# Modulated deformable convolution block with group normalisation, followed by a second layer

A Trainium2 kernel in raw Bass, and a series of changes to it. Each change is traced through the code, then its result is given.

The first layer works through each image in four steps of sixteen rows. In each step the tensor engine forms value projections, depthwise outputs and the output projection in the two banks of `ps_bg`, and forms offsets and masks in `ps_xy` and `ps_m`. The scalar engine normalises the loaded `win` and `tri`, empties the value and depthwise banks with `keep_values` and `keep_depthwise`, and builds the interpolation hats. The vector engine combines hats and masks into 25 shift weights, multiplies them with `val`, and adds the projection to the residual. Counting semaphores such as `bg_full`, `bg_free`, `pj_full` and `pj_added` order the engines, and work for the next step is issued inside the current one.

## The inputs

The reference program's inputs, by name, type and shape:

~~~text
x: float32 [8, 64, 64, 256]
L0_conv_dw_w: float32 [3, 3, 1, 256]
L0_conv_dw_b: float32 [256]
L0_conv_om_w: float32 [256, 864]
L0_conv_om_b: float32 [864]
L0_conv_vp_w: float32 [256, 256]
L0_conv_vp_b: float32 [256]
L0_conv_op_w: float32 [256, 256]
L1_conv_kernel: float32 [3, 3, 256, 256]
L1_conv_bias: float32 [256]
~~~

## The kernel

This version passes the check below. Parts that the changes do not touch are left out, as marked.

~~~python
from contextlib import ExitStack
import concourse.bass as bass
import numpy as np
from concourse import mybir
F32 = mybir.dt.float32
BF16 = mybir.dt.bfloat16
ALU = mybir.AluOpType
ACT = mybir.ActivationFunctionType
AX_X = mybir.AxisListType.X
P = 128
H = W = 64
HW = H * W
C = 256
CH = C // P
G, GC = 32, 8
TAPS = 9
Q = P // G
QR = H // Q
SR = 4
STEPS = QR // SR
TOK = SR * W
WR = SR + 4
VR, VW = QR + 4, W + 4
D5 = 5
SHIFTS = D5 * D5
C_PE = 6
PBUF = 4
DW_UNITS = 4
V_UNITS = GC // 2
BG_IMG = STEPS * DW_UNITS + (STEPS + 1) * V_UNITS
GROUP = C // 32
KROWS, CB = 3 * 32, P // 32
FARTHEST = H - 1
EPS = 1e-5
def at_least(eng, sem, value):
    if not isinstance(value, int) or value > 0:
        eng.wait_ge(sem, value)
def bg_before(n, j):
    return n * BG_IMG + (0 if j == 0 else j * (DW_UNITS + V_UNITS) + V_UNITS)
def row_groups(j):
    return [0, 1] if j == 0 else [j + 1]
def shares(count, part, parts):
    return range(count * part // parts, count * (part + 1) // parts)
def layer0_stats(nc, x, consts, tables, NI):
    with ExitStack() as ctx:
        sb = lambda name, shape, dt=F32: ctx.enter_context(nc.sbuf_tensor(name, shape, dt))
        sem = lambda name: ctx.enter_context(nc.semaphore(name))
# ... lines 48 to 54 left out
        with nc.Block() as block:
            @block.sync
            def _(sp):
                def image(n):
                    for h in range(CH):
                        at_least(sp, half_summed[h], n)
                        src = x[bass.ds(n, 1)].rearrange("n (h p) t -> (n h) p t", p=P)
                        sp.dma_start(xt[:, h, :], src[h]).then_inc(x_loaded[h], 16)
# ... lines 63 to 66 left out
            def _(dve):
                def image(n):
                    for h in range(CH):
                        dve.wait_ge(x_loaded[h], (n + 1) * 16)
                        if h == 0:
                            at_least(dve, kept, n)
                        for i in range(HW // 512):
                            last = nc.vector.bn_stats(bs[:, h, i, :], xt[:, h, 512 * i:512 * i + 512])
# ... lines 75 to 90 left out
def group_tables(nc, mv, consts, tables, NI, u):
    NS = NI * CH
    with ExitStack() as ctx:
        sb = lambda name, shape, dt=F32: ctx.enter_context(nc.sbuf_tensor(name, shape, dt))
        sem = lambda name: ctx.enter_context(nc.semaphore(name))
        mean = sb(u + "mean", [P, NS])
        var = sb(u + "var", [P, NS])
        ps = ctx.enter_context(nc.psum_tensor(u + "ps", [P, 2, 512], F32))
# ... lines 99 to 103 left out
                def after(ins):
                    dve_steps[0] += 1
                    ins.then_inc(v, 1)
                    dve.wait_ge(v, dve_steps[0])
# ... lines 108 to 122 left out
            def _(pe):
                pe.wait_ge(v, 1)
                nc.tensor.matmul(ps[:, 0, 0:NS], consts["mean8"][:, :], mean[:, :],
                                 start=True, stop=True).then_inc(pe_done, 1)
                pe.wait_ge(v, 5)
                nc.tensor.matmul(ps[:, 1, 0:NS], consts["mean8"][:, :], var[:, :],
                                 start=True, stop=True).then_inc(pe_done, 1)
            @block.scalar
            def _(act):
                act.wait_ge(v, 6)
                nc.scalar.activation(var[:, :], var[:, :], ACT.Sqrt).then_inc(act_done, 1)
def tap_rects(ky, kx):
    if ky == 0 and kx == 0:
        return [(0, 3, 0, 3)], []
    if ky == 0:
        return [(0, 3, 2, 3)], [(0, 3, 0, 2)]
    if kx == 0:
        return [(2, 3, 0, 3)], [(0, 2, 0, 3)]
    return [(2, 3, 2, 3)], [(0, 2, 0, 3), (2, 3, 0, 2)]
def layer0(nc, x, zeros, w_dram, x2, consts, tables, mv2, reach, NI):
    with ExitStack() as ctx:
        sb = lambda name, shape, dt=F32: ctx.enter_context(nc.sbuf_tensor(name, shape, dt))
        psum = lambda name, shape: ctx.enter_context(nc.psum_tensor(name, shape, F32))
        sem = lambda name: ctx.enter_context(nc.semaphore(name))
# ... lines 147 to 184 left out
        tri_loaded, tri_normed, gn_spread = sem("tri_loaded"), sem("tri_normed"), sem("gn_spread")
        bg_full, bg_free = sem("bg_full"), sem("bg_free")
        om_full, om_free, msk_free = sem("om_full"), sem("om_free"), sem("msk_free")
        abs_done, w0_done, hat_full = sem("abs_done"), sem("w0_done"), sem("hat_full")
        mwy_done, prod_done, wadd_done = sem("mwy_done"), sem("prod_done"), sem("wadd_done")
        pv_full, add_done, add_out = sem("pv_full"), sem("add_done"), sem("add_out")
        vadd_done = sem("vadd_done")
        acc_sent, xres_loaded = sem("acc_sent"), sem("xres_loaded")
        pj_full, pj_added, stats2 = sem("pj_full"), sem("pj_added"), sem("stats2")
        gn_kept = sem("gn_kept")
        x2_stored, over_done, aggr2 = sem("x2_stored"), sem("over_done"), sem("aggr2")
        mv_kept = sem("mv_kept")
        WL = 16 * 10
        VALUES_AT = [2, 3, 4]
        PROJECT_AT = TAPS - 4
        LATE_DW = 5
        def steps_of_images(eng, step, images_first):
            for j in range(STEPS):
                step(0, j, j == 0, False)
            if NI > 2:
                with eng.Fori(1, NI - 1) as n:
                    for j in range(STEPS):
                        step(n, j, False, False)
            for j in range(STEPS):
                step(NI - 1, j, False, j == STEPS - 1)
        def following(n, j):
            return (n, j + 1) if j < STEPS - 1 else (n + 1, 0)
        def previous(n, j):
            return (n, j - 1) if j > 0 else (n - 1, STEPS - 1)
        x_v = x.rearrange("n (h p) (r w) -> n p h r w", p=P, w=W)
        x2_v = x2.rearrange("n (h p) (r w) -> n p h r w", p=P, w=W)
        def image(v, n):
            return v[n] if isinstance(n, int) else v[bass.ds(n, 1)].rearrange("n p h r w -> p (n h) r w")
        def window_edge(q, j):
            lo = QR * q + SR * j - 2
            return max(0, -lo), WR - max(0, lo + WR - H)
        with nc.Block() as block:
            @block.sync
            def _(sp):
# ... lines 224 to 232 left out
                def load_window(n, j):
                    if not (isinstance(n, int) and n == 0 and j == 0):
                        n0, j0 = previous(n, j)
                        sp.wait_ge(bg_full, bg_before(n0, j0) + V_UNITS * len(row_groups(j0)))
                    for q in range(Q):
                        lo, hi = window_edge(q, j)
# ... lines 239 to 247 left out
                def load_tri(n, j, h):
                    at_least(sp, bg_full, bg_before(n, j) if h == 0 else
                             bg_before(n, j) + V_UNITS * len(row_groups(j)) + DW_UNITS // 2)
                    for ky in range(3):
                        dst = tri[32 * ky:32 * ky + 32, :, :, :, :]
# ... lines 253 to 263 left out
                def send_acc(n, j):
                    s = STEPS * n + j
                    at_least(sp, x2_stored, 16 * Q * s)
                    sp.wait_ge(vadd_done, (SHIFTS) * (s + 1))
                    sp.wait_ge(add_out, s + 1)
# ... lines 269 to 277 left out
                def store_x2(n, j):
                    s = STEPS * n + j
                    sp.wait_ge(stats2, 4 * (s + 1))
                    for q in range(Q):
                        r0 = QR * q + SR * j
                        sp.dma_start(image(x2_v, n)[:, :, r0:r0 + SR, :],
                                     xres[:, :, q, :].rearrange("p h (r w) -> p h r w", w=W))\
                            .then_inc(x2_stored, 16)
# ... lines 286 to 289 left out
                load_tri(0, 1, 0)
                def step(n, j, first, last):
                    if not first:
                        send_acc(*previous(n, j))
                    n2, j2 = following(*following(n, j))
                    more = not (isinstance(n, int) and n == NI - 1 and j >= STEPS - 2)
                    if more:
                        load_window(n2, j2)
                    if not last:
                        load_tri(*following(n, j), 1)
                    if more:
                        load_tri(n2, j2, 0)
                    if not first:
                        store_x2(*previous(n, j))
                steps_of_images(sp, step, None)
                send_acc(NI - 1, STEPS - 1)
                store_x2(NI - 1, STEPS - 1)
                sp.wait_ge(x2_stored, 16 * Q * STEPS * NI)
            def loads_before(n, j):
                return n * (STEPS * Q + 2) + j * Q + (1 if j > 0 else 0)
            def tri_loads_before(n, j, h):
                each = lambda j: 3 * Q + (1 if j in (0, STEPS - 1) else 0)
                return n * 2 * sum(each(i) for i in range(STEPS)) + 2 * sum(each(i) for i in range(j)) + h * each(j)
            @block.scalar
            def _(act):
# ... lines 315 to 318 left out
                act.wait_ge(val_zero, 1)
                def normalise(n, j):
                    n_loads = Q + (1 if j in (0, STEPS - 1) else 0)
                    nc.scalar.activation(gn[:, j % 2, :, :], tables[:, 0:2, bass.ds(n * CH, CH)], ACT.Copy)\
                        .then_inc(gn_kept, 1)
                    nc.scalar.activation(gn_tri[:, j % 2, :, :],
                                         gn_all[:, :, :, bass.ds(n * CH, CH)].rearrange("p c s n -> p (c s) n"),
                                         ACT.Copy).then_inc(gn_kept, 1)
                    act.wait_ge(gn_kept, 2 * (STEPS * n + j + 1))
                    act.wait_ge(win_loaded, 16 * (loads_before(n, j) + n_loads))
                    for h in range(CH):
                        scale, shift = gn[:, j % 2, 0, h:h + 1], gn[:, j % 2, 1, h:h + 1]
                        parts = [(0, Q, SR, WR)]
                        if j == 0:
                            parts = [(0, 1, 2, WR), (1, Q, 0, WR)]
                        elif j == STEPS - 1:
                            parts = [(0, Q - 1, SR, WR), (Q - 1, Q, SR, WR - 2)]
                        for q0, q1, r0, r1 in parts:
                            v = win[:, h, q0:q1, r0:r1, :]
                            last = nc.scalar.activation(v, v, ACT.Identity, bias=shift, scale=scale)
                    last.then_inc(win_normed, 1)
                def normalise_tri(n, j, h):
                    act.wait_ge(tri_loaded, 16 * (tri_loads_before(n, j, h) + 3 * Q + (1 if j in (0, STEPS - 1) else 0)))
                    parts = [(0, KROWS, 0, Q, 0, SR)]
                    if j == 0:
                        parts = [(0, KROWS, 0, 1, 1, SR), (32, 64, 0, 1, 0, 1), (64, KROWS, 0, 1, 0, 1),
                                 (0, KROWS, 1, Q, 0, SR)]
                    elif j == STEPS - 1:
                        parts = [(0, KROWS, 0, Q - 1, 0, SR), (0, KROWS, Q - 1, Q, 0, SR - 1),
                                 (0, 64, Q - 1, Q, SR - 1, SR)]
                    for c in range(CB):
                        for p0, p1, q0, q1, r0, r1 in parts:
                            v = tri[p0:p1, c, q0:q1, r0:r1, :]
                            last = nc.scalar.activation(v, v, ACT.Identity, bias=gn_tri[p0:p1, j % 2, 2 * c + 1, h:h + 1],
                                                        scale=gn_tri[p0:p1, j % 2, 2 * c, h:h + 1])
                    last.then_inc(tri_normed, 1)
                def keep_depthwise(n, j, h):
                    for u in range(2 * h, 2 * h + 2):
                        qp = u % 2
                        act.wait_ge(bg_full, bg_before(n, j) + V_UNITS * len(row_groups(j)) + u + 1)
                        nc.scalar.activation(xdw[:, h, 2 * qp:2 * qp + 2, :], ps_bg[:, u % 2, :], ACT.Identity,
                                             bias=dwb[:, h:h + 1]).then_inc(bg_free, 1)
                def keep_values(n, j, part, parts):
                    s = STEPS * n + j
                    if part == 0 and (not isinstance(s, int) or s > 2):
                        act.wait_ge(vadd_done, SHIFTS * (s - 2))
                    for i in shares(V_UNITS * len(row_groups(j)), part, parts):
                            g, cp, par = row_groups(j)[i // V_UNITS], i % V_UNITS, i % 2
                            unit = bg_before(n, j) + i
                            act.wait_ge(bg_full, unit + 1)
                            for c in (2 * cp, 2 * cp + 1):
                                src = ps_bg[:, par, (c % 2) * TOK:(c % 2 + 1) * TOK].rearrange("p (r w) -> p r w", w=W)
                                parts = [(0, P, 0, SR)]
                                if g == 0:
                                    parts = [(0, G, 2, SR), (G, 2 * G, 0, SR), (2 * G, P, 0, SR)]
                                elif g == STEPS:
                                    parts = [(0, 2 * G, 0, SR), (2 * G, 3 * G, 0, SR), (3 * G, P, 0, 2)]
                                for p0, p1, r0, r1 in parts:
                                    last = nc.scalar.activation(
                                        val[p0:p1, c, SR * g + r0:SR * g + r1, 2:2 + W], src[p0:p1, r0:r1, :],
                                        ACT.Identity, bias=vpb[p0:p1, c:c + 1])
                            last.then_inc(bg_free, 1)
                def hats(n, j, k):
                    t = (STEPS * n + j) * TAPS + k
                    par = (j + k) % 2
                    act.wait_ge(om_full, t + 1)
                    at_least(act, prod_done, t - 1)
                    nc.scalar.activation(msk[:, par, :], ps_m[:, 0, :], ACT.Identity,
                                         bias=omb[:, 18 + k:19 + k]).then_inc(msk_free, 1)
                    for a in range(2):
                        d, b, nb = ps_xy[:, par, a, :], omb[:, 2 * k + a:2 * k + a + 1], nomb[:, 2 * k + a:2 * k + a + 1]
                        nc.scalar.activation(hat[:, par, a, 1, :], d, ACT.Abs, bias=b).then_inc(abs_done, 1)
                    for a in range(2):
                        d, b, nb = ps_xy[:, par, a, :], omb[:, 2 * k + a:2 * k + a + 1], nomb[:, 2 * k + a:2 * k + a + 1]
                        nc.scalar.activation(hat[:, par, a, 0, :], d, ACT.Relu, bias=nb, scale=-1.0)
                        last = nc.scalar.activation(hat[:, par, a, 2, :], d, ACT.Relu, bias=b)
                    last.then_inc(om_free, 1)
                    act.wait_ge(abs_done, 1 + 2 * (t + 1))
                    if k == 0:
                        at_least(act, over_done, STEPS * n + j - 1)
                    nc.scalar.activation(over[:, :, :], hat[:, par, :, 1, :], ACT.Relu, bias=consts["minus1"][:, 0:1],
                                         accum_out=over_sum[:, j % 2, k:k + 1]).then_inc(w0_done, 1)
                    act.wait_ge(w0_done, t + 1)
                    nc.scalar.activation(hat[:, par, :, 1, :], hat[:, par, :, 1, :], ACT.Copy, bias=1.0,
                                         scale=-1.0).then_inc(hat_full, 1)
                def summed(n, j):
                    s = STEPS * n + j
                    act.wait_ge(add_done, SHIFTS * (s + 1))
                    at_least(act, acc_sent, 16 * CH * Q * s)
                    nc.scalar.activation(acc[:, 0:C_PE, :], ps_add[:, 0:C_PE, :], ACT.Copy).then_inc(add_out, 1)
                normalise(0, 0)
                normalise_tri(0, 0, 0)
                keep_values(0, 0, 0, 1)
                keep_depthwise(0, 0, 0)
                normalise_tri(0, 0, 1)
                keep_depthwise(0, 0, 1)
                hats(0, 0, 0)
                hats(0, 0, 1)
                def step(n, j, first, last):
                    if not last:
                        n1, j1 = following(n, j)
                        normalise(n1, j1)
                    for k in range(2, TAPS):
                        hats(n, j, k)
                        if not last:
                            if k in VALUES_AT:
                                keep_values(n1, j1, VALUES_AT.index(k), len(VALUES_AT))
                            if k == VALUES_AT[-1]:
                                normalise_tri(n1, j1, 0)
                    if not last:
                        keep_depthwise(n1, j1, 0)
                        normalise_tri(n1, j1, 1)
                        keep_depthwise(n1, j1, 1)
                        hats(n1, j1, 0)
                        hats(n1, j1, 1)
                    summed(n, j)
                steps_of_images(act, step, None)
            @block.tensor
            def _(pe):
                pe.wait_ge(weights_loaded, WL)
                pe.wait_ge(diag_made, CH * CB * 3)
                def depthwise(n, j, u):
                    h, qp = u // 2, u % 2
                    s = STEPS * n + j
                    if qp == 0:
                        pe.wait_ge(tri_normed, CH * s + h + 1)
                    if u >= 2 or (isinstance(s, int) and s < 2):
                        pe.wait_ge(bg_free, bg_before(n, j) + V_UNITS * len(row_groups(j)) + u - 1)
                    else:
                        pe.wait_ge(pj_added, 4 * (s - 2) + u + 3)
                    for kx in (1, 0, 2):
                        o0, o1 = max(0, 1 - kx), W - max(0, kx - 1)
                        for c in range(CB):
                            out = ps_bg[32 * c:32 * c + 32, u % 2, :].rearrange("p (q r w) -> p q r w", q=2, w=W)
                            src = tri[:, c, 2 * qp:2 * qp + 2, :, o0 + kx - 1:o1 + kx - 1]
                            mm = nc.tensor.matmul(out[:, :, :, o0:o1], diag[:, h, c, kx, :], src,
                                                  start=kx == 1, stop=kx == 2)
                    mm.then_inc(bg_full, 1)
                def values(n, j, i, ci):
                    g, cp, u = row_groups(j)[i // V_UNITS], i % V_UNITS, i
                    bank, c = u % 2, 2 * cp + ci
                    r0 = 0 if g == 0 else SR
                    if u == 0 and ci == 0:
                        pe.wait_ge(win_normed, STEPS * n + j + 1)
                    if ci == 0:
                        at_least(pe, bg_free, bg_before(n, j) + u - 1)
                    for h in range(CH):
                        for q in range(Q):
                            mm = nc.tensor.matmul(ps_bg[G * q:G * q + G, bank, ci * TOK:(ci + 1) * TOK],
                                                  vpw[:, h, c, :], win[:, h, q, r0:r0 + SR, :],
                                                  start=h == 0, stop=h == CH - 1)
                    if ci == 1:
                        mm.then_inc(bg_full, 1)
                def offsets(n, j, k, part=None):
                    t = (STEPS * n + j) * TAPS + k
                    par = (j + k) % 2
                    for i in range(3) if part is None else [part]:
                        if i == 0:
                            if k == 0:
                                pe.wait_ge(bg_free, bg_before(*following(n, j)))
                            at_least(pe, om_free, t - 1)
                        comp = (2 * k, 2 * k + 1, 18 + k)[i]
                        dst = (ps_xy[:, par, 0, :], ps_xy[:, par, 1, :], ps_m[:, 0, :])[i]
                        if i == 2:
                            at_least(pe, msk_free, t)
                        for h in range(CH):
                            for q in range(Q):
                                mm = nc.tensor.matmul(dst[G * q:G * q + G, :], omw[:, h, comp, :], xdw[:, h, q, :],
                                                      start=h == 0, stop=h == CH - 1)
                    if part in (None, 2):
                        mm.then_inc(om_full, 1)
                def project(n, j, u, tail=False):
                    s = STEPS * n + j
                    oh, tb = u // 2, u % 2
                    if u == 0:
                        pe.wait_ge(acc_sent, 16 * CH * Q * (s + 1))
                    if tail or u >= 2:
                        at_least(pe, pj_added, 4 * s + u - 1)
                    else:
                        pe.wait_ge(bg_free, bg_before(*following(*following(*following(n, j)))) - DW_UNITS + u - 1)
                    for h in range(CH):
                        mm = nc.tensor.matmul(ps_bg[:, u % 2, :], opw[:, h, P * oh:P * oh + P],
                                              acc_t[:, h, 512 * tb:512 * tb + 512], start=h == 0, stop=h == CH - 1)
                    mm.then_inc(pj_full, 1)
                def all_values(n, j, part, parts):
                    for i in shares(V_UNITS * len(row_groups(j)), part, parts):
                        for ci in range(2):
                            values(n, j, i, ci)
                def ahead(n, j, i):
                    if i < DW_UNITS:
                        depthwise(n, j, i)
                    else:
                        offsets(n, j, (i - DW_UNITS) // 3, (i - DW_UNITS) % 3)
                AHEAD = DW_UNITS + 2 * 3
                AT = {LATE_DW: 2, LATE_DW + 1: 3} | {12 + i: DW_UNITS + i for i in range(6)}
                def step(n, j, first, last):
                    s = STEPS * n + j
                    for k in range(2, TAPS):
                        offsets(n, j, k)
                        if not last:
                            if k in VALUES_AT:
                                all_values(*following(n, j), VALUES_AT.index(k), len(VALUES_AT))
                        if not first and k >= PROJECT_AT:
                            project(*previous(n, j), k - PROJECT_AT, last)
                    if not last:
                        ahead(*following(n, j), 0)
                        ahead(*following(n, j), 1)
                    for uv in range(SHIFTS):
                        if not last and uv in AT:
                            ahead(*following(n, j), AT[uv])
                        pe.wait_ge(pv_full, SHIFTS * s + uv + 1)
                        if uv == 0:
                            at_least(pe, add_out, s)
                        for c in range(0, C_PE, 2):
                            at = slice(c, min(c + 2, C_PE))
                            mm = nc.tensor.matmul(ps_add[:, at, :], consts["ident"][:, :], pv[:, uv % PBUF, at, :],
                                                  start=uv == 0, stop=uv == SHIFTS - 1)
                        mm.then_inc(add_done, 1)
                all_values(0, 0, 0, 1)
                for i in range(AHEAD):
                    ahead(0, 0, i)
                steps_of_images(pe, step, None)
                for u in range(4):
                    project(NI - 1, STEPS - 1, u, True)
            @block.gpsimd
            def _(pool):
                nc.gpsimd.memset(val[:, :, :, :], 0.0).then_inc(val_zero, 1)
            @block.vector
            def _(dve):
                dve.wait_ge(weights_loaded, WL)
                for h in range(CH):
                    for c in range(CB):
                        for kx in range(3):
                            nc.vector.tensor_scalar(diag[:, h, c, kx, :], eye3[:, :], dww[:, h, c, kx:kx + 1], None,
                                                    ALU.mult).then_inc(diag_made, 1)
                nc.vector.memset(over_max[:, :], 0.0).then_inc(diag_made, 1)
                dve.wait_ge(diag_made, CH * CB * 3 + 1)
                def weights(n, j, first):
                    s = STEPS * n + j
                    ws = wsum[:, :, :, :]
                    at_least(dve, pv_full, SHIFTS * s)
                    def mask_rows(k):
                        t, par = TAPS * s + k, (j + k) % 2
                        dve.wait_ge(hat_full, t + 1)
                        nc.vector.tensor_tensor(mwy[:, par, :, :], hat[:, par, 1, :, :],
                                                msk[:, par, :].unsqueeze(1).to_broadcast([P, 3, TOK]), ALU.mult)\
                            .then_inc(mwy_done, 1)
                    def product(dst, k, rect):
                        a, b, c, d = rect
                        par = (j + k) % 2
                        shape = [P, b - a, d - c, TOK]
                        return nc.vector.tensor_tensor(
                            dst, hat[:, par, 0, c:d, :].unsqueeze(1).to_broadcast(shape),
                            mwy[:, par, a:b, :].unsqueeze(2).to_broadcast(shape), ALU.mult)
                    mask_rows(0)
                    for k in range(TAPS):
                        t = TAPS * s + k
                        ky, kx = k // 3, k % 3
                        new, old = tap_rects(ky, kx)
                        dve.wait_ge(mwy_done, t + 1)
                        if k == 1:
                            at_least(dve, add_done, SHIFTS * s)
                            at_least(dve, vadd_done, SHIFTS * s)
                        if k > 1:
                            dve.wait_ge(wadd_done, (TAPS - 1) * s + k - 1)
                        for a, b, c, d in old:
                            product(prod[:, a:b, c:d, :], k, (a, b, c, d))
                        for a, b, c, d in new:
                            ins = product(ws[:, ky + a:ky + b, kx + c:kx + d, :], k, (a, b, c, d))
                        ins.then_inc(prod_done, 1)
                        if k + 1 < TAPS:
                            mask_rows(k + 1)
                        dve.wait_ge(prod_done, t + 1)
                        for a, b, c, d in old:
                            w = ws[:, ky + a:ky + b, kx + c:kx + d, :]
                            ins = nc.vector.tensor_tensor(w, w, prod[:, a:b, c:d, :], ALU.add)
                        if k > 0:
                            ins.then_inc(wadd_done, 1)
                        if not first and k >= PROJECT_AT:
                            residual(*previous(n, j), k - PROJECT_AT)
                    dve.wait_ge(wadd_done, (TAPS - 1) * (s + 1))
                def sample(n, j, first):
                    s = STEPS * n + j
                    dve.wait_ge(bg_free, bg_before(*following(n, j)))
                    at_least(dve, acc_sent, 16 * CH * Q * s)
                    def multiply(uv):
                        u, v = uv // D5, uv % D5
                        at_least(dve, add_done, SHIFTS * s + uv - PBUF + 1) if not isinstance(s, int) or s > 0 or uv >= PBUF else None
                        w_in = wsum[:, u, v, :].rearrange("p (r w) -> p r w", w=W).unsqueeze(1)\
                            .to_broadcast([P, GC, SR, W])
                        nc.vector.tensor_tensor(pv[:, uv % PBUF, :, :].rearrange("p c (r w) -> p c r w", w=W),
                                                val[:, 0:GC, SR * j + u:SR * j + u + SR, v:v + W], w_in, ALU.mult)\
                            .then_inc(pv_full, 1)
                    def add(uv):
                        a = acc[:, C_PE:GC, :]
                        dve.wait_ge(pv_full, SHIFTS * s + uv + 1)
                        p = pv[:, uv % PBUF, C_PE:GC, :]
                        if uv == 0:
                            ins = nc.vector.tensor_copy(a, p)
                        else:
                            dve.wait_ge(vadd_done, SHIFTS * s + uv)
                            ins = nc.vector.tensor_tensor(a, a, p, ALU.add)
                        ins.then_inc(vadd_done, 1)
                    multiply(0)
                    for uv in range(SHIFTS):
                        if uv + 1 < SHIFTS:
                            multiply(uv + 1)
                        add(uv)
                        if uv == 0:
                            if j == 1 and not (isinstance(n, int) and n == 0):
                                aggregate(n - 1)
                            if not first:
                                statistics(*previous(n, j))
                def residual(n, j, u):
                    s = STEPS * n + j
                    oh, tb = u // 2, u % 2
                    if u == 0:
                        dve.wait_ge(xres_loaded, 16 * Q * (s + 1))
                    dve.wait_ge(pj_full, 4 * s + u + 1)
                    v = xres[:, oh, 2 * tb:2 * tb + 2, :].rearrange("p q t -> p (q t)")
                    nc.vector.tensor_tensor(v, ps_bg[:, u % 2, :], v, ALU.add).then_inc(pj_added, 1)
                def statistics(n, j):
                    s = STEPS * n + j
                    dve.wait_ge(pj_added, 4 * (s + 1))
                    for u in range(4):
                        oh, tb = u // 2, u % 2
                        nc.vector.bn_stats(bs2[:, oh, 2 * j + tb, :], xres[:, oh, 2 * tb:2 * tb + 2, :].rearrange("p q t -> p (q t)"))\
                            .then_inc(stats2, 1)
                def aggregate(n):
                    for h in range(CH):
                        nc.vector.bn_aggr(mv_now[:, h, :], bs2[:, h, :, :]).then_inc(aggr2, 1)
                    dve.wait_ge(aggr2, CH * (n + 1))
                    nc.vector.tensor_scalar(mv2[:, bass.ds(n, 1), :, :].rearrange("p n h s -> p (n h s)"),
                                            mv_now[:, :, :].rearrange("p h s -> p (h s)"), 1.0, None,
                                            ALU.mult).then_inc(mv_kept, 1)
                def reach_of(n, j):
                    s = STEPS * n + j
                    nc.vector.tensor_reduce(consts["spare"][:, j % 2:j % 2 + 1], over_sum[:, j % 2, :], AX_X, ALU.max)\
                        .then_inc(over_done, 1)
                    dve.wait_ge(over_done, s + 1)
                    nc.vector.tensor_tensor(over_max[:, :], over_max[:, :], consts["spare"][:, j % 2:j % 2 + 1], ALU.max)
                def step(n, j, first, last):
                    weights(n, j, first)
                    reach_of(n, j)
                    sample(n, j, first)
                steps_of_images(dve, step, None)
                for u in range(4):
                    residual(NI - 1, STEPS - 1, u)
                statistics(NI - 1, STEPS - 1)
                dve.wait_ge(stats2, 4 * STEPS * NI)
                dve.wait_ge(mv_kept, NI - 1)
                aggregate(NI - 1)
                dve.wait_ge(mv_kept, NI)
                nc.vector.tensor_copy(reach[:, :], over_max[:, :]).then_inc(over_done, 1)
                dve.wait_ge(over_done, STEPS * NI + 1)
def layer0_any_offset(nc, x, w_dram, x2, consts, tables, mv2, reach, NI):
    R = FARTHEST
    PADH = H + 2 * R
    vpad = nc.dram_tensor("vpad", (C, PADH, PADH), F32, kind="Internal").ap()
    CT = 512
    with ExitStack() as ctx:
        sb = lambda name, shape, dt=F32: ctx.enter_context(nc.sbuf_tensor(name, shape, dt))
        sem = lambda name: ctx.enter_context(nc.semaphore(name))
# ... lines 682 to 709 left out
        ps = ctx.enter_context(nc.psum_tensor("g_ps", [P, 8, CT], F32))
# ... lines 711 to 713 left out
            def _(sp):
                sp.dma_start(ones[:, :], w_dram["mean256"]).then_inc(loaded, 16)
                sp.wait_ge(loaded, 16)
            @block.tensor
            def _(pe):
                pe.wait_ge(loaded, 16)
                nc.tensor.matmul(ps[:, 0, 0:1], ones[:, :], reach[:, :], start=True, stop=True).then_inc(flag_summed, 1)
            @block.vector
            def _(dve):
                dve.wait_ge(flag_summed, 1)
                nc.vector.tensor_scalar(flag[:, :], ps[:, 0, 0:1], 0.0, None, ALU.is_gt).then_inc(flag_made, 1)
                dve.wait_ge(flag_made, 1)
# ... lines 726 to 734 left out
        def take(eng, s, value):
            eng.wait_ge(s, value)
            eng.sem_clear(s)
# ... lines 738 to 742 left out
        with nc.Block() as block:
# ... lines 744 to 791 left out
            def _(act):
                with act.If(act.value_load(flag[0:1, 0:1], min_val=0, max_val=1) > 0):
                    act.wait_ge(s_weights, 16 * 7)
                    take(act, x_free, 1)
                    with act.Fori(0, NI) as n:
# ... lines 797 to 807 left out
                        for u in range(CH * HW // CT):
# ... lines 809 to 812 left out
                            take(act, chain_a, 1)
                            nc.scalar.nop().then_inc(v_read if u + 1 < CH * HW // CT else v_ready, 1)
                        with act.Fori(0, STEPS) as j:
                            for u in range(4):
# ... lines 817 to 820 left out
                                take(act, chain_a, 1)
                                nc.scalar.nop().then_inc(pj_read if u < 3 else pj_out, 1)
            @block.tensor
            def _(pe):
                with pe.If(pe.value_load(flag[0:1, 0:1], min_val=0, max_val=1) > 0):
                    pe.wait_ge(s_weights, 16 * 7)
                    with pe.Fori(0, NI) as n:
# ... lines 828 to 836 left out
                        with pe.Fori(0, STEPS) as j:
                            for u in range(27):
                                take(pe, dw_step if u == 0 else om_read, 1)
                                for h in range(CH):
                                    for q in range(Q):
# ... lines 842 to 844 left out
                            for u in range(4):
                                oh, tb = u // 2, u % 2
                                take(pe, acc_in if u == 0 else pj_read, 1)
                                for h in range(CH):
                                    mm = nc.tensor.matmul(ps[:, 0, :], opw[:, h, P * oh:P * oh + P],
# ... lines 850 to 853 left out
            def _(dve):
                def link(ins):
                    ins.then_inc(chain, 1)
                    take(dve, chain, 1)
                with dve.If(dve.value_load(flag[0:1, 0:1], min_val=0, max_val=1) > 0):
# ... lines 859 to 864 left out
                    with dve.Fori(0, NI) as n:
                        take(dve, x_normed_d, 1)
                        for h in range(CH):
                            dst = xdw[:, h, :].rearrange("p (r w) -> p r w", w=W)
                            for k in range(TAPS):
                                src = xpad[:, h, k // 3:k // 3 + H, k % 3:k % 3 + W]
                                if k == 0:
                                    link(nc.vector.tensor_scalar(dst, src, dww[:, h, 0:1], dwb[:, h:h + 1],
                                                                 ALU.mult, ALU.add))
                                else:
                                    link(nc.vector.scalar_tensor_tensor(out=dst, in0=src, scalar=dww[:, h, k:k + 1],
                                                                        in1=dst, op0=ALU.mult, op1=ALU.add))
# ... lines 877 to 938 left out
def layer1(nc, x2, w_dram, out, consts, tables, NI):
    CT = HW // 8
    CHUNKS = 8
    UNITS = CHUNKS * CH
    BANKS = 4
    PAD = H + 2
    with ExitStack() as ctx:
        sb = lambda name, shape, dt=F32: ctx.enter_context(nc.sbuf_tensor(name, shape, dt))
        sem = lambda name: ctx.enter_context(nc.semaphore(name))
# ... lines 948 to 962 left out
        ps_c = [ctx.enter_context(nc.psum_tensor(f"ps_c{i}", [P, 8, W], F32)) for i in range(BANKS)]
        ps_b = [ctx.enter_context(nc.psum_tensor(f"ps_b{i}", [P, 8, W], F32)) for i in range(2)]
        ps_alpha = ctx.enter_context(nc.psum_tensor("ps_alpha", [P, 512], F32))
# ... lines 966 to 974 left out
        QUARTERS = 4
# ... lines 976 to 984 left out
        def of_image(v, n):
            return v[n] if isinstance(n, int) else v[bass.ds(n, 1)].rearrange("n p h t -> p (n h) t")
        x2_v = x2.rearrange("n (h p) t -> n p h t", p=P)
        out_v = out.rearrange("n (h p) t -> n p h t", p=P)
        def pair(n, b):
            return n // 2 if isinstance(n, int) else (n - b) // 2
# ... lines 991 to 1029 left out
                def keep_beta(n, t):
                    act.wait_ge(beta_full, CHUNKS * n + t + 1)
                    at_least(act, box_done, CHUNKS * n)
                    nc.scalar.activation(beta[:, 8 * t + 1:8 * t + 9, 1:1 + W], ps_b[t % 2][:, :, :], ACT.Copy)\
                        .then_inc(beta_out, 1)
# ... lines 1035 to 1066 left out
                def mean_size(n, t):
                    i = CHUNKS * n + t
                    pe.wait_ge(halves_added, i + 1)
                    if not isinstance(i, int) or i > 1:
                        pe.wait_ge(beta_out, i - 1)
                    nc.tensor.matmul(ps_b[t % 2][:, :, :], mean256[:, :], size[:, t % 2, 0, :],
                                     start=True, stop=True).then_inc(beta_full, 1)
# ... lines 1074 to 1094 left out
            def _(pool):
                def image(n, b, last):
                    for u in range(UNITS):
                        t, oh = u // CH, u % CH
                        pool.wait_ge(affine_done, UNITS * n + u + 1)
                        v = xb[:, b, oh, CT * t:CT * t + CT]
                        nc.gpsimd.tensor_tensor(v, v, res[:, u % BANKS, :], ALU.add).then_inc(added, 1)
                images(pool, image)
# ... lines 1103 to 1116 left out
                def add_halves(n, t):
                    dve.wait_ge(sized, CHUNKS * n + t + 1)
                    nc.vector.tensor_tensor(size[:, t % 2, 0, :], size[:, t % 2, 0, :], size[:, t % 2, 1, :], ALU.add)\
                        .then_inc(halves_added, 1)
# ... lines 1121 to 1185 left out
def layout(inputs, NI=8):
    f = lambda name: np.asarray(inputs[name])
    halves = lambda a: np.ascontiguousarray(a.reshape((CH, P) + a.shape[1:]).swapaxes(0, 1))
    per_block = lambda a: np.ascontiguousarray(np.tile(a, (Q, 1)))
    mean8 = np.kron(np.eye(P // GC), np.full((GC, GC), 1.0 / GC)).astype(np.float32)
    return {
# ... lines 1192 to 1195 left out
        "eye3": np.tile(np.eye(32, dtype=np.float32), (3, 1)),
# ... lines 1197 to 1211 left out
def program(nc, d, out, NI=8):
    x2 = nc.dram_tensor("x2", (NI, C, HW), F32, kind="Internal").ap()
    with ExitStack() as ctx:
        sb = lambda name, shape, dt=F32: ctx.enter_context(nc.sbuf_tensor(name, shape, dt))
# ... lines 1216 to 1220 left out
        setup = ctx.enter_context(nc.semaphore("setup"))
        setup_v = ctx.enter_context(nc.semaphore("setup_v"))
        with nc.Block() as block:
            @block.sync
            def _(sp):
                sp.dma_start(consts["mean8"][:, :], d["mean8"]).then_inc(setup, 16)
                sp.wait_ge(setup, 16)
            @block.vector
            def _(dve):
                nc.vector.memset(consts["minus1"][:, :], -1.0).then_inc(setup_v, 1)
                dve.wait_ge(setup_v, 1)
# ... lines 1232 to 1236 left out
def kernel(**inputs):
# ... lines 1238 to 1241 left out
    for name, a in layout(inputs).items():
        arrays[f"in_{name}_dram"] = a
        d[name] = nc.dram_tensor(f"in_{name}_dram", a.shape, mybir.dt.from_np(a.dtype), kind="ExternalInput").ap()
    n = inputs["x"].shape[0]
    out = nc.dram_tensor("out_0_dram", (n, C, HW), F32, kind="ExternalOutput").ap()
# ... lines 1247 to 1251 left out
~~~

## The check

Each version is built for the chip and then run in the instruction-level simulator with its race detector on. The run must end, and the outputs must be finite and agree with the reference within bounds. A version can fail by a data race (a PSUM bank conflict among them), a semaphore race, a deadlock, NaN or inf, wrong values, a read of memory that it has not written, or a refusal by the build. The simulator fills memory that was never written with NaN and refuses most reads of bytes that still belong to an earlier tile.

## Change 1, to the kernel above

~~~diff
--- before.py
+++ after.py
@@ -196,8 +196,8 @@
         mv_kept = sem("mv_kept")
         WL = 16 * 10
         VALUES_AT = [2, 3, 4]
-        PROJECT_AT = TAPS - 4
-        LATE_DW = 5
+        DW_AT = 5
+        LATE_DW = 1
         def steps_of_images(eng, step, images_first):
             for j in range(STEPS):
                 step(0, j, j == 0, False)
@@ -423,10 +423,11 @@
                         if not last:
                             if k in VALUES_AT:
                                 keep_values(n1, j1, VALUES_AT.index(k), len(VALUES_AT))
-                            if k == VALUES_AT[-1]:
+                            if k == DW_AT - 2:
                                 normalise_tri(n1, j1, 0)
+                            if k == DW_AT:
+                                keep_depthwise(n1, j1, 0)
                     if not last:
-                        keep_depthwise(n1, j1, 0)
                         normalise_tri(n1, j1, 1)
                         keep_depthwise(n1, j1, 1)
                         hats(n1, j1, 0)
@@ -442,10 +443,10 @@
                     s = STEPS * n + j
                     if qp == 0:
                         pe.wait_ge(tri_normed, CH * s + h + 1)
-                    if u >= 2 or (isinstance(s, int) and s < 2):
+                    if u < 2 or (isinstance(s, int) and s < 2):
                         pe.wait_ge(bg_free, bg_before(n, j) + V_UNITS * len(row_groups(j)) + u - 1)
                     else:
-                        pe.wait_ge(pj_added, 4 * (s - 2) + u + 3)
+                        pe.wait_ge(pj_added, 4 * (s - 2) + u + 1)
                     for kx in (1, 0, 2):
                         o0, o1 = max(0, 1 - kx), W - max(0, kx - 1)
                         for c in range(CB):
@@ -495,7 +496,7 @@
                     if tail or u >= 2:
                         at_least(pe, pj_added, 4 * s + u - 1)
                     else:
-                        pe.wait_ge(bg_free, bg_before(*following(*following(*following(n, j)))) - DW_UNITS + u - 1)
+                        pe.wait_ge(bg_free, bg_before(*following(*following(*following(n, j)))) - DW_UNITS + u + 1)
                     for h in range(CH):
                         mm = nc.tensor.matmul(ps_bg[:, u % 2, :], opw[:, h, P * oh:P * oh + P],
                                               acc_t[:, h, 512 * tb:512 * tb + 512], start=h == 0, stop=h == CH - 1)
@@ -518,11 +519,13 @@
                         if not last:
                             if k in VALUES_AT:
                                 all_values(*following(n, j), VALUES_AT.index(k), len(VALUES_AT))
-                        if not first and k >= PROJECT_AT:
-                            project(*previous(n, j), k - PROJECT_AT, last)
-                    if not last:
-                        ahead(*following(n, j), 0)
-                        ahead(*following(n, j), 1)
+                            if k == DW_AT:
+                                ahead(*following(n, j), 0)
+                                ahead(*following(n, j), 1)
+                        if not first and k > DW_AT:
+                            project(*previous(n, j), k - DW_AT - 1, last)
+                    if not first:
+                        project(*previous(n, j), 3, last)
                     for uv in range(SHIFTS):
                         if not last and uv in AT:
                             ahead(*following(n, j), AT[uv])
@@ -594,8 +597,8 @@
                             ins = nc.vector.tensor_tensor(w, w, prod[:, a:b, c:d, :], ALU.add)
                         if k > 0:
                             ins.then_inc(wadd_done, 1)
-                        if not first and k >= PROJECT_AT:
-                            residual(*previous(n, j), k - PROJECT_AT)
+                        if not first and k >= DW_AT:
+                            residual(*previous(n, j), k - DW_AT)
                     dve.wait_ge(wadd_done, (TAPS - 1) * (s + 1))
                 def sample(n, j, first):
                     s = STEPS * n + j
~~~

The change moves units 0 and 1 of the next step's `depthwise`, with their `keep_depthwise`, to tap 5, delays each `project` by a tap, and adjusts the waits on `ps_bg`. Two things are to be checked: whether each bank of `ps_bg` is emptied before `depthwise` or `project` refills it, and whether `offsets` has finished reading `xdw` for the current step when `keep_depthwise` writes it.

In step s PE issues `values` of step s + 1 at taps 2 to 4, `depthwise` 0 and 1 at tap 5, `project` 0 to 3 at taps 6, 7, 8 and after the loop, and `depthwise` 2 and 3 at shifts 1 and 2. `depthwise` 0 and 1 await the last two `values` reads. `project` 0 and 1 await `keep_depthwise` of units 0 and 1, and `project` 2 and 3 await residuals 0 and 1. Later `depthwise` 2 and 3 await residuals 2 and 3. Each bank is emptied before its refill.

`xdw` is indexed `xdw[:, h, q, :]`, with no step parity, so both steps share it. At k = 5 the scalar engine runs `keep_depthwise(n1, j1, 0)`, which waits only for `bg_full` and overwrites half h = 0. PE still has `offsets` for taps 6 to 8 to issue, reading both halves.

In step 0, `offsets(0, 0, 6)` waits for `om_free` at 5 and `msk_free` at 6. The hats of taps 4 and 5 reach those counts, ahead of `keep_depthwise`. Nothing orders the read against the write, and a late read takes the next step's data.

Verdict: it fails with a data race.

Result: the version failed with a data race.

~~~text
RaceCondition: Single-core race (core 0)
READ(xdw) without proper synchronization with prior op WRITE(xdw) which is Activation instruction #147, but this READ is only synchronized with Activation instructions through #137.
Prior Instruction I-1645 : ACT Activation wait:S[bg_full]>=17 out=[dt.float32@xdw_set:[[2048, 128], [1, 512]]] in=[dt.float32@ps_bg_set:[[1024, 128], [1, 512]], dt.float32@dwb_set:[[2, 128], [1, 1]], 1, 0] func=ActivationFunctionType.Identity  update:S[bg_free]++1
Current Instruction I-4496 :  PE Matmult wait:S[om_free]>=5 out=[dt.float32@ps_xy_set:[[1024, 32], [1, 256]]] in=[dt.float32@xdw_set:[[2048, 128], [1, 256]], dt.float32@omw_set+384:[[1728, 128], [1, 32]]] start_tensor_calc=True stop_tensor_calc=False tile_size=(128, 32) tile_position=(0, 0) 
~~~

## Change 2, to the kernel above

~~~diff
--- before.py
+++ after.py
@@ -461,7 +461,11 @@
                     if u == 0 and ci == 0:
                         pe.wait_ge(win_normed, STEPS * n + j + 1)
                     if ci == 0:
-                        at_least(pe, bg_free, bg_before(n, j) + u - 1)
+                        s = STEPS * n + j
+                        if u < 2 and (not isinstance(s, int) or s > 2):
+                            pe.wait_ge(pj_added, 4 * (s - 3) + u + 3)
+                        else:
+                            at_least(pe, bg_free, bg_before(n, j) + u - 1)
                     for h in range(CH):
                         for q in range(Q):
                             mm = nc.tensor.matmul(ps_bg[G * q:G * q + G, bank, ci * TOK:(ci + 1) * TOK],
~~~

The change makes units 0 and 1 of `values`, from the fourth step on, wait on `pj_added` instead of on `bg_free`. Two things are to be checked: whether `keep_depthwise` has read the previous step's `depthwise` units 2 and 3 out of `ps_bg` before `values` overwrites those banks, and whether the `pj_added` count awaited is always reached without depending on these `values`.

PE issues `values` of step s at taps 2 to 4 of step s - 1. The two banks last held `depthwise` 2 and 3 of step s - 1, issued at shifts 5 and 6 of step s - 2. Shift 12 of step s - 2 issues tap 0 of `offsets` for step s - 1, whose line `pe.wait_ge(bg_free, bg_before(*following(n, j)))` awaits `bg_before` of step s. For s = 3 that is 28, where the removed waits were 27 and 28. Count 28 includes `keep_depthwise` for both units, and the Trainium skill's TensorE page has matmuls start in program order. The banks are therefore read before `values` writes.

For s = 3 the new wait is `pj_added` at 3 and 4. `residual` 2 and 3 of step 0 supply these counts at taps 7 and 8 of step 1. `depthwise` 0 and 1 of step 2 wait for `4 * (s - 2) + u + 3` with s = 2, the same 3 and 4, and PE issues them in step 1. PE has already passed these counts when `values` asks in step 2, so no new dependence arises.

Verdict: it passes the check.

Result: the version passed the check.

## Change 3, to the kernel above

~~~diff
--- before.py
+++ after.py
@@ -195,9 +195,6 @@
         x2_stored, over_done, aggr2 = sem("x2_stored"), sem("over_done"), sem("aggr2")
         mv_kept = sem("mv_kept")
         WL = 16 * 10
-        VALUES_AT = [2, 3, 4]
-        PROJECT_AT = TAPS - 4
-        LATE_DW = 5
         def steps_of_images(eng, step, images_first):
             for j in range(STEPS):
                 step(0, j, j == 0, False)
@@ -421,9 +418,8 @@
                     for k in range(2, TAPS):
                         hats(n, j, k)
                         if not last:
-                            if k in VALUES_AT:
-                                keep_values(n1, j1, VALUES_AT.index(k), len(VALUES_AT))
-                            if k == VALUES_AT[-1]:
+                            keep_values(n1, j1, k - 2, TAPS - 2)
+                            if k == 4:
                                 normalise_tri(n1, j1, 0)
                     if not last:
                         keep_depthwise(n1, j1, 0)
@@ -442,10 +438,10 @@
                     s = STEPS * n + j
                     if qp == 0:
                         pe.wait_ge(tri_normed, CH * s + h + 1)
-                    if u >= 2 or (isinstance(s, int) and s < 2):
+                    if u < 2 or (isinstance(s, int) and s < 2):
                         pe.wait_ge(bg_free, bg_before(n, j) + V_UNITS * len(row_groups(j)) + u - 1)
                     else:
-                        pe.wait_ge(pj_added, 4 * (s - 2) + u + 3)
+                        pe.wait_ge(pj_added, 4 * (s - 2) + u - 1)
                     for kx in (1, 0, 2):
                         o0, o1 = max(0, 1 - kx), W - max(0, kx - 1)
                         for c in range(CB):
@@ -492,10 +488,10 @@
                     oh, tb = u // 2, u % 2
                     if u == 0:
                         pe.wait_ge(acc_sent, 16 * CH * Q * (s + 1))
-                    if tail or u >= 2:
+                    if tail:
                         at_least(pe, pj_added, 4 * s + u - 1)
                     else:
-                        pe.wait_ge(bg_free, bg_before(*following(*following(*following(n, j)))) - DW_UNITS + u - 1)
+                        pe.wait_ge(bg_free, bg_before(*following(*following(*following(n, j)))) - DW_UNITS + u + 1)
                     for h in range(CH):
                         mm = nc.tensor.matmul(ps_bg[:, u % 2, :], opw[:, h, P * oh:P * oh + P],
                                               acc_t[:, h, 512 * tb:512 * tb + 512], start=h == 0, stop=h == CH - 1)
@@ -510,20 +506,21 @@
                     else:
                         offsets(n, j, (i - DW_UNITS) // 3, (i - DW_UNITS) % 3)
                 AHEAD = DW_UNITS + 2 * 3
-                AT = {LATE_DW: 2, LATE_DW + 1: 3} | {12 + i: DW_UNITS + i for i in range(6)}
+                EARLY = 2
+                AT = {9: 2, 10: 3} | {14 + i: DW_UNITS + i for i in range(6)}
+                PROJECT_AT = {2: 0, 3: 1, 12: 2, 13: 3}
                 def step(n, j, first, last):
                     s = STEPS * n + j
                     for k in range(2, TAPS):
                         offsets(n, j, k)
                         if not last:
-                            if k in VALUES_AT:
-                                all_values(*following(n, j), VALUES_AT.index(k), len(VALUES_AT))
-                        if not first and k >= PROJECT_AT:
-                            project(*previous(n, j), k - PROJECT_AT, last)
+                            all_values(*following(n, j), k - 2, TAPS - 2)
                     if not last:
-                        ahead(*following(n, j), 0)
-                        ahead(*following(n, j), 1)
+                        for i in range(EARLY):
+                            ahead(*following(n, j), i)
                     for uv in range(SHIFTS):
+                        if not first and uv in PROJECT_AT:
+                            project(*previous(n, j), PROJECT_AT[uv], last)
                         if not last and uv in AT:
                             ahead(*following(n, j), AT[uv])
                         pe.wait_ge(pv_full, SHIFTS * s + uv + 1)
@@ -553,7 +550,7 @@
                                                     ALU.mult).then_inc(diag_made, 1)
                 nc.vector.memset(over_max[:, :], 0.0).then_inc(diag_made, 1)
                 dve.wait_ge(diag_made, CH * CB * 3 + 1)
-                def weights(n, j, first):
+                def weights(n, j):
                     s = STEPS * n + j
                     ws = wsum[:, :, :, :]
                     at_least(dve, pv_full, SHIFTS * s)
@@ -594,8 +591,6 @@
                             ins = nc.vector.tensor_tensor(w, w, prod[:, a:b, c:d, :], ALU.add)
                         if k > 0:
                             ins.then_inc(wadd_done, 1)
-                        if not first and k >= PROJECT_AT:
-                            residual(*previous(n, j), k - PROJECT_AT)
                     dve.wait_ge(wadd_done, (TAPS - 1) * (s + 1))
                 def sample(n, j, first):
                     s = STEPS * n + j
@@ -624,11 +619,13 @@
                         if uv + 1 < SHIFTS:
                             multiply(uv + 1)
                         add(uv)
-                        if uv == 0:
-                            if j == 1 and not (isinstance(n, int) and n == 0):
-                                aggregate(n - 1)
-                            if not first:
-                                statistics(*previous(n, j))
+                        if not first and uv in RESIDUAL_AT:
+                            residual(*previous(n, j), RESIDUAL_AT[uv])
+                    if j == 1 and not (isinstance(n, int) and n == 0):
+                        aggregate(n - 1)
+                    if not first:
+                        statistics(*previous(n, j))
+                RESIDUAL_AT = {5: 0, 6: 1, 15: 2, 16: 3}
                 def residual(n, j, u):
                     s = STEPS * n + j
                     oh, tb = u // 2, u % 2
@@ -658,7 +655,7 @@
                     dve.wait_ge(over_done, s + 1)
                     nc.vector.tensor_tensor(over_max[:, :], over_max[:, :], consts["spare"][:, j % 2:j % 2 + 1], ALU.max)
                 def step(n, j, first, last):
-                    weights(n, j, first)
+                    weights(n, j)
                     reach_of(n, j)
                     sample(n, j, first)
                 steps_of_images(dve, step, None)
~~~

The change spreads `values` over taps 2 to 8, moves `project` and `residual` into the shift loop, and reassigns the waits on `ps_bg`. Two things are to be checked: whether `residual` 2 and 3 have read `ps_bg` before the next step's first `values` units overwrite it, and whether the waits among `project`, `residual`, `multiply` and `depthwise` units 2 and 3 form no cycle.

In step s PE issues `project` 2 and 3 of step s - 1 before shifts 12 and 13, and the vector engine reads them in `residual` after `add(15)` and `add(16)`. Before leaving the step PE passes `pe.wait_ge(pv_full, SHIFTS * s + uv + 1)` with uv = 24, the increment of `multiply(24)`. `multiply(18)` to `multiply(24)` stand behind both residuals on the vector queue, which the Trainium skill's PSUM page calls strict FIFO, with updates firing on completion. The next `values` belong to the following step, so both banks have been read.

`residual` 0 and 1 follow `multiply(6)` and `multiply(7)`, which need `add_done` for shifts up to 2 and 3. PE issues `project` 0 and 1 just before those shifts, and `depthwise` 2 and 3, which await these residuals, only at 9 and 10. `residual` 2 and 3 follow `multiply(16)` and `multiply(17)`, which need shifts up to 12 and 13, directly behind `project` 2 and 3. Those projects await `bg_free` from `keep_depthwise`, whose own wait is `bg_full`, or residuals 0 and 1 in the last step. Each of these waits points backwards, so no circle closes among them.

Verdict: it passes the check.

Result: the version passed the check.

## Change 4, to the kernel above

~~~diff
--- before.py
+++ after.py
@@ -442,10 +442,10 @@
                     s = STEPS * n + j
                     if qp == 0:
                         pe.wait_ge(tri_normed, CH * s + h + 1)
-                    if u >= 2 or (isinstance(s, int) and s < 2):
+                    if u < 2 or (isinstance(s, int) and s < 2):
                         pe.wait_ge(bg_free, bg_before(n, j) + V_UNITS * len(row_groups(j)) + u - 1)
                     else:
-                        pe.wait_ge(pj_added, 4 * (s - 2) + u + 3)
+                        pe.wait_ge(pj_added, 4 * (s - 2) + u - 1)
                     for kx in (1, 0, 2):
                         o0, o1 = max(0, 1 - kx), W - max(0, kx - 1)
                         for c in range(CB):
~~~

The change swaps the waits in `depthwise`: units 0 and 1 now wait on `bg_free`, and units 2 and 3 on a lower count of `pj_added`. Two things are to be checked: whether `residual` has read `project` units 2 and 3 from `ps_bg` before `depthwise` units 0 and 1 write there, and whether `keep_depthwise` has emptied those banks before units 2 and 3 write.

In step 1 PE issues `project` 0 to 3 of step 0 at taps 5 to 8, then `depthwise` 0 and 1 of step 2. Unit 0 writes bank 0, which `project` 2 filled and `residual` 2 reads, making the third `pj_added` increment. Unit 0 now waits for `bg_free` at 20 + 4 + 0 - 1 = 23, a count `project` 0 already awaited. The highest `pj_added` count PE has awaited is 2, at `project` 3. `tri_normed` at 5 comes from the scalar engine at tap 4, and `offsets` at tap 8 reaches back only to the products of tap 5, while `residual` 2 follows tap 7.

So `depthwise` 0 and `residual` 2 use one bank and the same quadrants unordered. Two engines at once on one bank and quadrant collide, and the `start=kx == 1` matmul can replace the sum before it is read. Unit 1 stands likewise against `residual` 3.

Units 2 and 3 hold: unit 2 still awaits `tri_normed` at 6, which `normalise_tri` for h = 1 raises behind `keep_depthwise` of units 0 and 1 on the strict FIFO scalar queue.

Verdict: it fails with a data race.

Result: the version failed with a data race.

~~~text
PsumBankConflict: PSUM bank conflict (core 0): DVE READ(ps_bg) and the earlier PE WRITE(ps_bg) both use PSUM bank 3, partitions 0-31, and nothing orders them: the earlier instruction is PE instruction #878 and engine DVE is only synchronized with PE instructions through #867. Two engines may not access one 2048-byte PSUM bank within the same 32-partition quadrant at the same time, reads included and whether or not their bytes overlap (here partitions 0-31 on PE and 0-127 on DVE): the bank is one single-ported RAM per partition and the hardware does not arbitrate. On trn2 the NEFF runs to completion and NRT reports TRAINIUM_NC_ERROR_TYPE_PSUM_COLLISION (NRT_EXEC_COMPLETED_WITH_ERR, code 1004), a colliding read can return corrupted data and a colliding Activation or DVE write is mostly dropped; measured for every pairing of a PE write, an Activation read or write and a DVE read or write in one block, clean across quadrants and across banks. Order the two with a semaphore wait, or put them on different banks. (neuron-cc's scheduler fences such pairs, in a pass concourse does not run; Tile serializes the accesses to each PSUM bank.)
[cut]
~~~
